# Reordering of the TensorE work within each edge-group step of the segment-reduction and MLP block

A Trainium2 kernel in raw Bass, reviewed for correctness before it was run.

## The reference

~~~python
import numpy as np
import jax
import jax.numpy as jnp
def _softmax(x, axis=-1):
    return jax.nn.softmax(x, axis=axis)
def _gelu(x):
    return jax.nn.gelu(x, approximate=True)
def _silu(x):
    return jax.nn.silu(x)
def _sigmoid(x):
    return jax.nn.sigmoid(x)
def _layernorm(x, axis=-1, eps=1e-05):
    m = jnp.mean(x, axis=axis, keepdims=True)
    v = jnp.var(x, axis=axis, keepdims=True)
    return (x - m) / jnp.sqrt(v + eps)
def _scatter_add(tgt, idx, src, axis=0):
    return tgt.at[idx].add(src)
def _segment_sum(src, seg, n):
    return jax.ops.segment_sum(src, seg, n)
kernel_name = 'mk_gnn_preln_d2_gnn_r64_64d637'
def setup_inputs(seed: int=0):
    np.random.seed(seed)
    _w = jnp.asarray
    def _rec_inputs():
        import jax
        import jax.numpy as jnp
        _gk = jax.random.key(seed)
        x = -0.0005121 + 1.001 * jax.random.normal(jax.random.fold_in(_gk, 1), (100000, 64), jnp.float32)
        src = jax.random.randint(jax.random.fold_in(_gk, 2), (50000,), 0, 100000, jnp.int32)
        dst = jax.random.randint(jax.random.fold_in(_gk, 3), (50000,), 0, 100000, jnp.int32)
        _o = jnp.argsort(dst, stable=True)
        src = src[_o]
        dst = dst[_o]
        edge_attr_32 = -5.16925e-05 + 1.00005 * jax.random.normal(jax.random.fold_in(_gk, 13), (50000, 32), jnp.float32)
        edge_weight = jax.random.uniform(jax.random.fold_in(_gk, 15), (50000,), jnp.float32, 0.0, 0.999999)
        return (x, src, dst, edge_attr_32, edge_weight)
    x, src, dst, edge_attr_32, edge_weight = _rec_inputs()
    def _L0_gnn_setup():
        import jax, jax.numpy as jnp
        import numpy as np
        N_NODES = 50000
        N_EDGES = 12500
        D_IN = 64
        D_OUT = 64
        key = jax.random.key(seed)
        k_feat, k_src, k_dst, k_ew, k_wn, k_bn, k_ws = jax.random.split(key, 7)
        feat = jax.random.normal(k_feat, (N_NODES, D_IN), dtype=jnp.float32)
        src = jax.random.randint(k_src, (N_EDGES,), 0, N_NODES, dtype=jnp.int64)
        dst = jax.random.randint(k_dst, (N_EDGES,), 0, N_NODES, dtype=jnp.int64)
        edge_weight = jax.random.uniform(k_ew, (N_EDGES,), dtype=jnp.float32)
        W_neigh = jax.random.normal(k_wn, (D_IN, D_OUT), dtype=jnp.float32) / np.sqrt(D_IN)
        b_neigh = jax.random.normal(k_bn, (D_OUT,), dtype=jnp.float32) * 0.01
        W_self = jax.random.normal(k_ws, (D_OUT, D_IN), dtype=jnp.float32) / np.sqrt(D_IN)
        return {'feat': feat, 'src': src, 'dst': dst, 'edge_weight': edge_weight, 'W_neigh': W_neigh, 'b_neigh': b_neigh, 'W_self': W_self}
    _L0_gnn_all = _L0_gnn_setup()
    _L0_gnn_in = {k: v for k, v in _L0_gnn_all.items() if k in ('W_neigh', 'b_neigh', 'W_self')}
    del _L0_gnn_all
    def _L1_gnn_setup():
        import jax, jax.numpy as jnp
        import numpy as np
        N_NODES = 100000
        N_EDGES = 50000
        EDGE_OUT = 32
        HID = 128
        NODE_OUT = 64
        N_GRAPHS = 16
        key = jax.random.key(seed)
        ks = jax.random.split(key, 9)
        x = jax.random.normal(ks[0], (N_NODES, 64), dtype=jnp.float32)
        edge_index = jax.random.randint(ks[1], (2, N_EDGES), 0, N_NODES, dtype=jnp.int64)
        edge_attr = jax.random.normal(ks[2], (N_EDGES, EDGE_OUT), dtype=jnp.float32)
        u = jax.random.normal(ks[3], (N_GRAPHS, 1), dtype=jnp.float32)
        batch = jnp.sort(jax.random.randint(ks[4], (N_NODES,), 0, N_GRAPHS, dtype=jnp.int64))
        d_in = 3 * EDGE_OUT + 1
        W1 = jax.random.normal(ks[5], (d_in, HID), dtype=jnp.float32) / np.sqrt(d_in)
        b1 = jnp.zeros((HID,), dtype=jnp.float32)
        W2 = jax.random.normal(ks[6], (HID, NODE_OUT), dtype=jnp.float32) / np.sqrt(HID)
        b2 = jnp.zeros((NODE_OUT,), dtype=jnp.float32)
        return {'x': x, 'edge_index': edge_index, 'edge_attr': edge_attr, 'u': u, 'batch': batch, 'W1': W1, 'b1': b1, 'W2': W2, 'b2': b2}
    _L1_gnn_all = _L1_gnn_setup()
    _L1_gnn_in = {k: v for k, v in _L1_gnn_all.items() if k in ('u', 'W1', 'b1', 'W2', 'b2')}
    del _L1_gnn_all
    return {'x': x, 'src': src, 'dst': dst, 'edge_attr_32': edge_attr_32, 'edge_weight': edge_weight, 'L0_gnn_W_neigh': _L0_gnn_in['W_neigh'], 'L0_gnn_b_neigh': _L0_gnn_in['b_neigh'], 'L0_gnn_W_self': _L0_gnn_in['W_self'], 'L1_gnn_u': _L1_gnn_in['u'], 'L1_gnn_W1': _L1_gnn_in['W1'], 'L1_gnn_b1': _L1_gnn_in['b1'], 'L1_gnn_W2': _L1_gnn_in['W2'], 'L1_gnn_b2': _L1_gnn_in['b2']}
def reference(x, src, dst, edge_attr_32, edge_weight, L0_gnn_W_neigh, L0_gnn_b_neigh, L0_gnn_W_self, L1_gnn_u, L1_gnn_W1, L1_gnn_b1, L1_gnn_W2, L1_gnn_b2):
    import jax
    import jax.numpy as jnp
    def _L0_gnn_ref(feat, src, dst, edge_weight, W_neigh, b_neigh, W_self):
        import jax, jax.numpy as jnp
        import numpy as np
        N_NODES = 50000
        N_EDGES = 12500
        D_IN = 64
        D_OUT = 64
        msg = feat[src] * edge_weight[:, None]
        agg = jax.ops.segment_sum(msg, dst, num_segments=feat.shape[0])
        neigh_feat = agg @ W_neigh + b_neigh
        self_feat = feat @ W_self.T
        return neigh_feat + self_feat
    def _L1_gnn_ref(x, edge_index, edge_attr, u, batch, W1, b1, W2, b2):
        import jax, jax.numpy as jnp
        import numpy as np
        N_NODES = 100000
        N_EDGES = 50000
        EDGE_OUT = 32
        HID = 128
        NODE_OUT = 64
        N_GRAPHS = 16
        N = x.shape[0]
        row = edge_index[0]
        seg_sum = jax.ops.segment_sum(edge_attr, row, num_segments=N)
        seg_max = jax.ops.segment_max(edge_attr, row, num_segments=N)
        cnt = jax.ops.segment_sum(jnp.ones((edge_attr.shape[0], 1), edge_attr.dtype), row, num_segments=N)
        seg_mean = seg_sum / jnp.maximum(cnt, 1.0)
        seg_max = jnp.where(cnt > 0, seg_max, 0.0)
        h = jnp.concatenate([seg_sum, seg_max, seg_mean, u[batch]], axis=1)
        h = jax.nn.relu(h @ W1 + b1)
        return h @ W2 + b2
    edge_index = jnp.stack([src, dst])
    batch0 = jnp.zeros((100000,), jnp.int32)
    h = jnp.maximum(_layernorm(x, axis=-1), 0.0)
    x = x + _L0_gnn_ref(h, src, dst, edge_weight, L0_gnn_W_neigh, L0_gnn_b_neigh, L0_gnn_W_self)
    h = jnp.maximum(_layernorm(x, axis=-1), 0.0)
    x = x + _L1_gnn_ref(h, edge_index, edge_attr_32, L1_gnn_u, batch0, L1_gnn_W1, L1_gnn_b1, L1_gnn_W2, L1_gnn_b2)
    return x
_drawn_inputs = setup_inputs
def setup_inputs(seed=0):
    import zlib
    import numpy as np
    out = dict(_drawn_inputs(seed))
    spreads = {'L1_gnn_b1': (0.0, 0.1), 'L1_gnn_b2': (0.0, 0.1)}
    factors = {'L0_gnn_b_neigh': 6.786}
    for name, (base, spread) in spreads.items():
        noise = np.random.default_rng([zlib.crc32(name.encode()), seed]).standard_normal(out[name].shape)
        drawn = base * np.exp(spread * noise) if base else spread * noise
        out[name] = jnp.asarray(drawn.astype(out[name].dtype))
    for name, factor in factors.items():
        out[name] = (out[name] * factor).astype(out[name].dtype)
    return out
~~~

## The kernel before

This version passed the check below.

Parts that the change does not touch are left out, as marked.

~~~python
import math
from contextlib import ExitStack
import concourse.bass as bass
from concourse import mybir
F32 = mybir.dt.float32
BF16 = mybir.dt.bfloat16
F16 = mybir.dt.float16
I32 = mybir.dt.int32
U32 = mybir.dt.uint32
ALU = mybir.AluOpType
ACT = mybir.ActivationFunctionType
AX = mybir.AxisListType.X
P = 128
GT = 8
DIGIT = 32
FLT_MAX = 3.4028234663852886e38
EPS = 1e-5
class Own:
    def __init__(self, sem, paced):
        self.sem, self.paced, self.done, self.n, self.at, self.per = sem, paced, 0, 0, None, 0
    def fold(self):
        self.done += self.n
# ... lines 23 to 42 left out
    def __call__(self, ins):
        value = self.note(ins)
        self.eng.wait_ge(self.sem, value)
        if self.paced is not None and not isinstance(value, int):
            self.eng.sem_inc(self.paced, 1)
def graph_layers(nc, x, src, dst, attr, weight, w_neigh, b_neigh, w_self, u, w1, b1, w2, b2, out):
    N, D = x.shape
    E, DE = attr.shape
    HID = w1.shape[1]
    KU = 3 * DE
    FT = E // P
    TAIL = E - FT * P
    NW = -(-N // P)
    LASTN = N - (NW - 1) * P
    NG = 2 * (-(-(FT + 1) // (2 * GT)))
    NT = NG * GT
    FG = FT // GT
    RT = FT - FG * GT
    RE = DE + 1
    PARTS = 3
    KEY = PARTS * D // 2
    RM = KEY + 1
    LANES = DIGIT * DIGIT
    assert D == 64 and DE == 32 and HID == P and 0 < TAIL < P and NW <= LANES and FG % 2 == 0
    ctx = ExitStack()
    with ctx:
        def sb(name, shape, dt=F32):
            return ctx.enter_context(nc.sbuf_tensor(name, shape, dt))
        def sem(name):
            return ctx.enter_context(nc.semaphore(name))
        def dram(name, shape, dt=F32):
            return nc.dram_tensor(name, shape, dt, kind="Internal").ap()
        ROWS = E + P + 48
# ... lines 76 to 121 left out
        CODES = ("lane", "dst", "node")
# ... lines 123 to 184 left out
        ps = [ctx.enter_context(nc.psum_tensor(f"ps{n}", [P, 512], F32)) for n in range(8)]
# ... lines 186 to 196 left out
        TRIPS = NG // 2
# ... lines 198 to 295 left out
        def rank_act(act, own, r, stage=None):
# ... lines 297 to 300 left out
            def step(g, b, count):
                own.step(g, 2 + (stage is not None))
                act.wait_ge(r["h"], g + 1)
                act.sem_inc(paced["act"], 1)
# ... lines 305 to 314 left out
                act.sem_inc(r["t_used"], 1)
                if stage is not None:
                    if isinstance(g, int) and g == 0:
                        own.skip()
                    else:
# ... lines 320 to 363 left out
        def norm_scale(dve, own, b, count, scale):
            dve.wait_ge(ln["root"], count)
            own(nc.vector.reciprocal(stat[b][:, 2, :], stat[b][:, 3, :]))
            if scale is not None:
                own(nc.vector.tensor_tensor(stat[b][:, 2, :], stat[b][:, 2, :], scale, ALU.mult))
            return nc.vector.scalar_tensor_tensor(h[b][:, :, :], xc[b][:, :, :], 0.0, wide(stat[b][:, 2, :]),
# ... lines 370 to 399 left out
        ATTR_LOADS = FG // 2 + 2
        MG = FG + 1
# ... lines 402 to 407 left out
        with nc.Block() as block:
# ... lines 409 to 564 left out
            def _(pe):
                def tally(g, b, first=False, final=False):
                    pe.wait_ge(hg["oh"], g + 1)
                    for c in range(3):
                        for k in range(GT):
                            last = nc.tensor.matmul(ps[c][0:DIGIT, 0:DIGIT], oh_hi[b][:, c, k, :], oh_lo[b][:, c, k, :],
                                                    start=(first and k == 0), stop=(final and k == GT - 1))
                    last.then_inc(hg["used"], 1)
                pe.wait_ge(made["const"], 1)
# ... lines 574 to 599 left out
        with nc.Block() as block:
# ... lines 601 to 661 left out
            def _(dve):
# ... lines 663 to 669 left out
                def step(g, b, count):
# ... lines 671 to 675 left out
                    dve.sem_inc(msg["x_used"], 1)
                    if isinstance(g, int) and g == 0:
                        for _ in range(3):
                            own.skip()
# ... lines 680 to 727 left out
                        step(i * 2 + b, b, i + 1)
                        stage_rows(act, own, idx_lane, to_lane, i * 2 + (b + 1), 1 - b, i + (b + 1))
                    own.end(FG // 2)
                step(FG, 0, FG // 2 + 1)
                own.fold()
                done = own.done
                with act.If(act.value_load(unsorted_i[0:1, 0:1], min_val=0, max_val=1) > 0):
                    rank_act(act, own, r_dst)
                    own.fold()
                with act.Else():
                    act.sem_inc(own.sem, own.done - done)
        with nc.Block() as block:
            @block.gpsimd
            def _(pool):
                own = own_waits(pool, "pool")
                scatter_rows(pool, by_node.rearrange("p t c -> (p t) c"), to_node)
            @block.sync
            def _(sp):
                sp.dma_start(rows[:, 0:FT, :], by_lane[:, 0:FT, :]).then_inc(loaded["lane"], 16)
                sp.dma_start(rows[0:TAIL, FT, :], by_lane[0:TAIL, FT, :]).then_inc(loaded["lane"], 16)
                sp.wait_ge(loaded["lane"], 32)
            @block.vector
            def _(dve):
                own = own_waits(dve, "dve")
                dve.wait_ge(loaded["lane"], 32)
                own(nc.vector.tensor_copy(code_i[:, 0:NT], rows[:, :, DE]))
                own(nc.vector.tensor_scalar(code_i[:, :], code_i[:, :], 7, None, ALU.arith_shift_right))
                digits_of(own, "node", code_i)
                rank_dve(dve, own, r_node, "node", idx_node)
            @block.tensor
            def _(pe):
                rank_pe(pe, r_node)
            @block.scalar
            def _(act):
                own = own_waits(act, "act")
                def stage(g, b, count):
                    act.wait_ge(r_node["idx"], g + 1)
                    act.sem_inc(paced["act"], 1)
                    stage_rows(act, own, idx_node, to_node, g, b, count)
                act.wait_ge(loaded["lane"], 32)
                rank_act(act, own, r_node, stage)
        QT = 4
        QG = -(-(FT + 1) // QT)
        QR = FT - (QG - 1) * QT
        q = {n: sem(f"q_{n}") for n in ("staged", "a_ps", "a_used", "s_used", "flags", "scanned", "run", "cnt_ps", "inv",
                                        "inv_ps", "u", "sums", "h_ps", "hid", "v_ps", "row")}
        v_out = [sem(f"v_out{b}") for b in range(2)]
        assert QG % 2 == 0 and QG * QT + QT <= NT
        c_ps = [ps[4][:, QT * b:QT * b + QT] for b in range(2)]
        def over_edges(eng, step):
            step(0, 0, 1)
            step(1, 1, 1)
            with eng.Fori(0, QG // 2 - 2) as i:
                for b in range(2):
                    step(i * 2 + (2 + b), b, i + 2)
            step(QG - 2, 0, QG // 2)
            step(QG - 1, 1, QG // 2)
        with nc.Block() as block:
            @block.sync
            def _(sp):
                sp.dma_start(rows[:, 0:FT, :], by_node[:, 0:FT, :]).then_inc(loaded["node"], 16)
                sp.dma_start(rows[0:TAIL, FT, :], by_node[0:TAIL, FT, :]).then_inc(loaded["node"], 16)
                sp.wait_ge(made["node_copy"], 1)
                sp.dma_start(near_f[1:P, :], node_f[0:P - 1, :]).then_inc(loaded["shift"], 16)
                sp.dma_start(near_f[0:1, 1:NT], node_f[P - 1:P, 0:NT - 1]).then_inc(loaded["shift"], 16)
                sp.wait_ge(made["sign"], 1)
                sp.dma_start(near_f[0:P - 1, :], node_f[1:P, :]).then_inc(loaded["shift"], 16)
                sp.dma_start(near_f[P - 1:P, 0:NT - 1], node_f[0:1, 1:NT]).then_inc(loaded["shift"], 16)
                def store(g, b):
                    sp.wait_ge(q["row"], g + 1)
                    sp.sem_inc(paced["sp"], 1)
                    sp.dma_start(mlp_row[bass.ds(g * (QT * P), QT * P), :].rearrange("(t p) c -> p t c", p=P),
                                 v_row[b][:, :, :]).then_inc(v_out[b], 16)
                prime(sp, v_out)
                with sp.Fori(0, QG // 2 - 1) as i:
                    for b in range(2):
                        store(i * 2 + b, b)
                store(QG - 2, 0)
                sp.wait_ge(q["row"], QG)
                sp.dma_start(mlp_row[(QG - 1) * QT * P:FT * P, :].rearrange("(t p) c -> p t c", p=P),
                             v_row[1][:, 0:QR, :]).then_inc(v_out[1], 16)
                sp.dma_start(mlp_row[FT * P:E, :], v_row[1][0:TAIL, QR, :]).then_inc(v_out[1], 16)
                sp.wait_ge(v_out[0], 16 * (QG // 2 + 1))
                sp.wait_ge(v_out[1], 16 * (QG // 2 + 2))
            @block.gpsimd
            def _(pool):
                own = own_waits(pool, "pool")
                def stage(g, b):
                    pool.wait_ge(q["a_used"], g + 1)
                    pool.sem_inc(paced["pool"], 1)
                    nc.gpsimd.tensor_copy(
                        s_st[b][:, :, :], sign_b[:, bass.ds(g * QT, QT)].unsqueeze(2).to_broadcast([P, QT, KU]))
                    own(nc.gpsimd.tensor_copy(
                        a_st[b][:, :, 0:2 * DE].rearrange("p t (n c) -> p t n c", n=2),
                        rows[:, bass.ds(g * QT, QT), 0:DE].unsqueeze(2).to_broadcast([P, QT, 2, DE])))
                    pool.sem_inc(q["staged"], 1)
                pool.wait_ge(made["keys"], 1)
                stage(0, 0)
                with pool.Fori(0, QG // 2) as i:
                    own.loop(i, 2)
                    for b in range(2):
                        stage(i * 2 + (b + 1), 1 - b)
                    own.end(QG // 2)
            @block.vector
            def _(dve):
                own = own_waits(dve, "dve")
                own(nc.vector.memset(near_f[0:1, 0:1], -3.0))
                dve.wait_ge(loaded["node"], 32)
                own(nc.vector.tensor_copy(node_f[:, :], rows[:, :, DE]))
                dve.sem_inc(made["node_copy"], 1)
                for t in (run[1], uT[1]):
                    own(nc.vector.memset(t[:, :], 0.0))
                dve.wait_ge(loaded["shift"], 32)
                own(nc.vector.tensor_tensor(near_f[:, :], near_f[:, :], node_f[:, :], ALU.is_equal))
                own(nc.vector.tensor_scalar(sign_b[:, :], near_f[:, :], 2.0, -1.0, ALU.mult, ALU.add))
                own(nc.vector.memset(near_f[:, :], -3.0))
                dve.sem_inc(made["sign"], 1)
                dve.wait_ge(loaded["shift"], 64)
                own(nc.vector.tensor_tensor(near_f[:, :], near_f[:, :], node_f[:, :], ALU.is_equal))
                own(nc.vector.tensor_scalar(key_v[:, :], node_f[:, :], 1.0, None, ALU.add))
                own(nc.vector.tensor_tensor(near_f[:, :], near_f[:, :], key_v[:, :], ALU.mult))
                own(nc.vector.tensor_tensor(key_v[:, :], node_f[:, :], near_f[:, :], ALU.subtract))
                dve.sem_inc(made["keys"], 1)
                def mean(g, b, g1):
                    dve.wait_ge(q["inv_ps"], g1)
                    own(nc.vector.tensor_tensor(uT[b][2 * DE:KU, :], run[b][0:DE, :], ps[5][0:DE, :], ALU.mult))
                    dve.sem_inc(q["u"], 1)
                def row_value(g, b, g1, count):
                    dve.wait_ge(q["v_ps"], g1)
                    dve.wait_ge(v_out[b], count * 16)
                    nc.vector.tensor_copy(v_row[b][:, :, KEY], key_v[:, bass.ds(g * QT, QT)])
                    return own.note(nc.vector.tensor_tensor(
                        sq[:, 0:QT, :], ps[6 + b][:, 0:QT * D].rearrange("p (k c) -> p k c", c=D),
                        c0b[:, :].unsqueeze(1).to_broadcast([P, QT, D]), ALU.subtract))
                def row_parts(b, valued):
                    dve.wait_ge(own.sem, valued)
                    split(own, v_row[b][:, :, :], sq[:, 0:QT, :], rest[:, 0:QT, :]).then_inc(q["row"], 1)
                def step(g, b, count):
                    own.step(g, 8)
                    first = isinstance(g, int) and g == 0
                    c = 1 - b
                    dve.wait_ge(q["flags"], g + 1)
                    own(nc.vector.tensor_tensor_scan(run[b][:, :], keep[b][:, :], aT[b][:, :], run[c][:, 511:512],
                                                     ALU.mult, ALU.add))
                    dve.sem_inc(q["run"], 1)
                    if first:
                        own.skip()
                    else:
                        mean(g - 1, c, g)
                    maxed = own.note(nc.vector.tensor_tensor_scan(
                        uT[b][DE:2 * DE, :], cut[b][DE:2 * DE, :], aT[b][DE:2 * DE, :], uT[c][DE:2 * DE, 511:512],
                        ALU.min, ALU.max))
                    early = isinstance(g, int) and g < 2
                    if early:
                        own.skip()
                    else:
                        valued = row_value(g - 2, b, g - 1, count - 1)
                    dve.wait_ge(own.sem, maxed)
                    dve.sem_inc(q["scanned"], 1)
                    dve.wait_ge(q["cnt_ps"], g + 1)
                    own(nc.vector.reciprocal(inv[b][:, :], c_ps[b]))
                    dve.sem_inc(q["inv"], 1)
                    if early:
                        for _ in range(3):
                            own.skip()
                    else:
                        row_parts(b, valued)
                own.fold()
                over_edges(dve, step)
                own.steps_end(QG)
                mean(QG - 1, 1, QG)
                for b in range(2):
                    row_parts(b, row_value(QG - 2 + b, b, QG - 1 + b, QG // 2))
            @block.tensor
            def _(pe):
                def transposes(g, b):
                    pe.wait_ge(q["staged"], g + 1)
                    pe.wait_ge(q["s_used"], g + 1)
                    for k in range(QT):
                        nc.tensor.matmul(ps[0][0:KU, P * k:P * k + P], a_st[b][:, k, :], ident[:, :], start=True, stop=True)
                    for k in range(QT):
                        last = nc.tensor.matmul(ps[1][0:KU, P * k:P * k + P], s_st[b][:, k, :], identb[:, :],
                                                start=True, stop=True)
                    last.then_inc(q["a_ps"], 1)
                def hidden(g, b, g1):
                    pe.wait_ge(q["u"], g1)
                    pe.wait_ge(q["sums"], g1)
                    nc.tensor.matmul(ps[2 + b][:, :], w1_sb[:, :], uT[b][:, :], start=True, stop=True).then_inc(q["h_ps"], 1)
                def outer(g, b, g1):
                    pe.wait_ge(q["hid"], g1)
                    for k in range(QT):
                        last = nc.tensor.matmul(ps[6 + b][:, D * k:D * k + D], hid[b][:, P * k:P * k + P], w2_sb[:, :],
                                                start=True, stop=True)
                    last.then_inc(q["v_ps"], 1)
                def step(g, b, count):
                    pe.wait_ge(q["run"], g + 1)
                    for k in range(QT):
                        last = nc.tensor.matmul(c_ps[b][:, k:k + 1], run[b][2 * DE:2 * DE + 1, P * k:P * k + P],
                                                ones[2 * DE:2 * DE + 1, 0:1], start=True, stop=True)
                    last.then_inc(q["cnt_ps"], 1)
                    if not (isinstance(g, int) and g < 2):
                        outer(g - 2, b, g - 1)
                    if not (isinstance(g, int) and g == 0):
                        hidden(g - 1, 1 - b, g)
                    pe.wait_ge(q["inv"], g + 1)
                    for k in range(QT):
                        last = nc.tensor.matmul(ps[5][0:DE, P * k:P * k + P], inv[b][:, k:k + 1].to_broadcast([P, DE]),
                                                ident[:, :], start=True, stop=True)
                    last.then_inc(q["inv_ps"], 1)
                    if not (isinstance(g, int) and g == QG - 1):
                        transposes(g + 2, b)
                transposes(0, 0)
                transposes(1, 1)
                over_edges(pe, step)
                outer(QG - 2, 0, QG - 1)
                hidden(QG - 1, 1, QG)
                outer(QG - 1, 1, QG)
            @block.scalar
            def _(act):
                own = own_waits(act, "act")
                act.sem_inc(q["a_used"], 2)
                act.sem_inc(q["s_used"], 1)
                act.sem_inc(q["scanned"], 2)
                def evacuate(g, b):
                    act.wait_ge(q["a_ps"], g + 1)
                    act.sem_inc(paced["act"], 1)
                    act.wait_ge(q["scanned"], g + 1)
                    act.sem_inc(paced["act"], 1)
                    nc.scalar.activation(aT[b][:, :], ps[0][0:KU, :], ACT.Copy)
                    nc.scalar.activation(keep[b][:, :], ps[1][0:KU, :], ACT.Relu)
                    own(nc.scalar.activation(cut[b][DE:2 * DE, :], ps[1][DE:2 * DE, :], ACT.Copy, scale=FLT_MAX))
                    act.sem_inc(q["flags"], 1)
                    act.sem_inc(q["s_used"], 1)
                    act.sem_inc(q["a_used"], 1)
                def relu(g, b, g1):
                    act.wait_ge(q["h_ps"], g1)
                    act.sem_inc(paced["act"], 1)
                    own(nc.scalar.activation(hid[b][:, :], ps[2 + b][:, :], ACT.Relu, bias=hbias[:, :]))
                    act.sem_inc(q["hid"], 1)
                def sums(g, b):
                    act.wait_ge(q["run"], g + 1)
                    act.sem_inc(paced["act"], 1)
                    own(nc.scalar.activation(uT[b][0:DE, :], run[b][0:DE, :], ACT.Copy))
                    act.sem_inc(q["sums"], 1)
                def step(g, b, count):
                    own.step(g, 3)
                    sums(g, b)
                    if isinstance(g, int) and g == 0:
                        own.skip()
                    else:
                        relu(g - 1, 1 - b, g)
                    if isinstance(g, int) and g == QG - 1:
                        own.skip()
                    else:
                        evacuate(g + 2, b)
                evacuate(0, 0)
                evacuate(1, 1)
                own.fold()
                over_edges(act, step)
                own.steps_end(QG)
                relu(QG - 1, 1, QG)
        RING = 4
        WG = -(-NW // GT)
        WF = (N // P) // GT
        WR = N // P - WF * GT
        MEAN = -(-E * P // N)
        CH = min(P, -(-(MEAN + 4 * math.isqrt(MEAN)) // 32) * 32)
        OWN_CHUNKS = 5
        ACT_CHUNKS = GT - OWN_CHUNKS
        AHEAD = RING - 1
        assert WF == WG - 1 and (WG - 2) % RING == 0
        tables = (message, mlp_row)
        def in_rows(at, shape, dt=F32):
            size = shape[0] * shape[1] * (shape[2] if len(shape) > 2 else 1)
            flat = rows[:, :, :].rearrange("p t c -> p (t c)")[:, at:at + size]
            if dt == BF16:
                flat = flat.bitcast(BF16)
            if len(shape) == 2:
                return flat.rearrange("p (k c) -> p k c", k=shape[0])
            return flat.rearrange("p (n k c) -> p n k c", n=shape[0], k=shape[1])
        XW, MW = GT * D, 2 * GT * RM
        x_in = [in_rows(b * XW, (GT, D)) for b in range(RING)]
        y = [in_rows((RING + b) * XW, (GT, D)) for b in range(RING)]
        chunk = [in_rows(2 * RING * XW + b * MW, (2, GT, RM)) for b in range(RING)]
        parts = [in_rows(2 * RING * XW + b * MW, (2, GT, RM), BF16) for b in range(RING)]
        assert 2 * RING * XW + RING * MW <= NT * RE
        w = {n: sem(f"win_{n}") for n in ("x_short", "rows_used", "biased", "pick0", "pick1", "h", "hT_ps", "hT", "o_ps", "y")}
        x_loaded = [sem(f"win_x_loaded{b}") for b in range(RING)]
        rows_loaded = [sem(f"win_rows_loaded{b}") for b in range(RING)]
        own_loaded = [sem(f"win_own_loaded{b}") for b in range(RING)]
        stored = [sem(f"win_stored{b}") for b in range(RING)]
        def over_windows(eng, step, before=2, after=0):
            for g in range(before):
                step(g, g % RING, g // RING + 1)
            with eng.Fori(0, (WG - before - after) // RING) as i:
                for j in range(before, before + RING):
                    step(i * RING + j, j % RING, i + (j // RING + 1))
            for g in range(WG - after, WG):
                step(g, g % RING, g // RING + 1)
        def nodes_of(table, g):
            return table[bass.ds(g * (GT * P), GT * P), :].rearrange("(k p) c -> p k c", p=P)
        def last_nodes(table):
            return (table[WF * GT * P:(WF * GT + WR) * P, :].rearrange("(k p) c -> p k c", p=P), table[N - N % P:N, :])
        with nc.Block() as block:
            @block.sync
            def _(sp):
                at = [sp.alloc_register(f"at{k}") for k in range(GT)]
                def step(g, b, count):
                    sp.reg_load(at, starts[0:1, 0, bass.ds(g * GT, GT)])
                    sp.wait_ge(ln["centred"], g + (MG + 1 - RING))
                    sp.sem_inc(paced["sp"], 1)
                    sp.wait_ge(w["biased"], g + 1)
                    sp.sem_inc(paced["sp"], 1)
                    if isinstance(g, int) and g == WG - 1:
                        full, short = last_nodes(x)
                        sp.dma_start(x_in[b][0:N % P, WR, :], short).then_inc(w["x_short"], 16)
                        sp.wait_ge(w["x_short"], 16)
                        sp.dma_start(x_in[b][:, 0:WR, :], full).then_inc(x_loaded[b], 16)
                    else:
                        sp.dma_start(x_in[b][:, :, :], nodes_of(x, g)).then_inc(x_loaded[b], 16)
                    sp.wait_ge(w["rows_used"], g + 1)
                    sp.sem_inc(paced["sp"], 1)
                    for k in range(GT):
                        sp.dma_start(chunk[b][0:CH, 0, k, :], message[bass.ds(sp.snap(at[k]), CH), :]).then_inc(rows_loaded[b], 16)
                over_windows(sp, step, 1, 1)
            @block.gpsimd
            def _(pool):
                at = [pool.alloc_register(f"own_at{k}") for k in range(OWN_CHUNKS)]
                pool.sem_inc(w["biased"], RING)
                def load(g, b):
                    k0 = GT - OWN_CHUNKS
                    pool.reg_load(at, starts[0:1, 1, bass.ds(g * GT + k0, OWN_CHUNKS)])
                    pool.wait_ge(w["rows_used"], g + 1)
                    pool.sem_inc(paced["pool"], 1)
                    for k in range(OWN_CHUNKS):
                        pool.dma_start(chunk[b][0:CH, 1, k0 + k, :], mlp_row[bass.ds(pool.snap(at[k]), CH), :]).then_inc(own_loaded[b], 16)
                def step(g, b, count):
                    if not (isinstance(g, int) and g + AHEAD >= WG):
                        load(g + AHEAD, (b + AHEAD) % RING)
                    pool.wait_ge(x_loaded[b], count * 16)
                    pool.sem_inc(paced["pool"], 1)
                    pool.wait_ge(stored[b], count * 16)
                    pool.sem_inc(paced["pool"], 1)
                    nc.gpsimd.tensor_tensor(y[b][:, :, :], x_in[b][:, :, :], biasb[:, :].unsqueeze(1).to_broadcast([P, GT, D]),
                                            ALU.add).then_inc(w["biased"], 1)
                for g in range(AHEAD):
                    load(g, g)
                over_windows(pool, step, 0, 2 + RING)
            @block.vector
            def _(dve):
                own = own_waits(dve, "dve")
                def finish(g, b, g1):
                    dve.wait_ge(w["o_ps"], g1)
                    dve.wait_ge(w["biased"], g1 + RING)
                    nc.vector.tensor_tensor(y[b][:, :, :], y[b][:, :, :], ps[4 + b][:, :].rearrange("p (k c) -> p k c", c=D),
                                            ALU.add).then_inc(w["y"], 1)
                def one_hot(n, c):
                    nc.vector.tensor_tensor(pick[c][0:CH, n, :, :], iota_n[0:CH, :].unsqueeze(1).to_broadcast([CH, GT, P]),
                                            near[c][0:CH, n, :].unsqueeze(2).to_broadcast([CH, GT, P]),
                                            ALU.is_equal).then_inc(w[f"pick{n}"], 1)
                def step(g, b, count):
                    own.step(g, 4)
                    c = b % 2
                    dve.wait_ge(x_loaded[b], count * 16)
                    norm_centre(own, c, x_in[b])
                    dve.wait_ge(rows_loaded[b], count * (16 * (2 * GT - OWN_CHUNKS)))
                    dve.wait_ge(own_loaded[b], count * (16 * OWN_CHUNKS))
                    own(nc.vector.tensor_tensor(
                        near[c][0:CH, :, :], chunk[b][0:CH, :, :, KEY],
                        first_of[0:CH, bass.ds(g * GT, GT)].unsqueeze(1).to_broadcast([CH, 2, GT]), ALU.subtract))
                    one_hot(0, c)
                    norm_sum(dve, c, g + (MG + 1))
                    if not (isinstance(g, int) and g < 2):
                        finish(g - 2, (b - 2) % RING, g - 1)
                    one_hot(1, c)
                    norm_scale(dve, own, c, g + (MG + 1), None).then_inc(w["h"], 1)
                own.fold()
                over_windows(dve, step)
                own.steps_end(WG)
                for g in (WG - 2, WG - 1):
                    finish(g, g % RING, g + 1)
            @block.tensor
            def _(pe):
                pe.sem_inc(w["rows_used"], RING)
                def selves(g, b):
                    pe.wait_ge(w["hT"], g + 1)
                    for k in range(4):
                        last = nc.tensor.matmul(ps[4 + b][:, P * k:P * k + P], hT[b % 2][:, k, :], wsT2[:, :],
                                                start=False, stop=(k == 3))
                    last.then_inc(w["o_ps"], 1)
                def step(g, b, count):
                    for n in range(2):
                        if n == 1 and not (isinstance(g, int) and g == 0):
                            selves(g - 1, (b - 1) % RING)
                        pe.wait_ge(w[f"pick{n}"], g + 1)
                        for k in range(GT):
                            for part in range(PARTS):
                                last = nc.tensor.matmul(
                                    ps[4 + b][:, D * k:D * k + D], pick[b % 2][0:CH, n, k, :], parts[b][0:CH, n, k, D * part:D * part + D],
                                    start=(n == 0 and k == 0 and part == 0), stop=False)
                    last.then_inc(w["rows_used"], 1)
                    pe.wait_ge(w["h"], g + 1)
                    transpose_h(pe, b % 2, w["hT_ps"])
                over_windows(pe, step)
                selves(WG - 1, (WG - 1) % RING)
            @block.scalar
            def _(act):
                prime(act, stored)
                def store(g, b, g1):
                    act.wait_ge(w["y"], g1)
                    act.sem_inc(paced["act"], 1)
                    if isinstance(g, int) and g == WG - 1:
                        full, short = last_nodes(out)
                        act.dma_start(full, y[b][:, 0:WR, :]).then_inc(stored[b], 16)
# ... lines 1142 to 1151 left out
                def step(g, b, count):
                    norm_square(act, b % 2, g + (MG + 1))
                    norm_root(act, b % 2, g + (MG + 1))
                    if not (isinstance(g, int) and g + AHEAD >= WG):
                        load(g + AHEAD, (b + AHEAD) % RING)
                    if not (isinstance(g, int) and g < 2):
                        store(g - 2, (b - 2) % RING, g - 1)
                    act.wait_ge(w["hT_ps"], g + 1)
# ... lines 1160 to 1233 left out
_INS = ['x', 'src', 'dst', 'edge_attr_32', 'edge_weight', 'L0_gnn_W_neigh', 'L0_gnn_b_neigh', 'L0_gnn_W_self',
        'L1_gnn_u', 'L1_gnn_W1', 'L1_gnn_b1', 'L1_gnn_W2', 'L1_gnn_b2']
_OUTS = [((100000, 64), 'float32')]
def kernel(**inputs):
# ... lines 1238 to 1243 left out
    for name in _INS:
        a = _np.ascontiguousarray(inputs[name])
        arrays[f"in_{name}_dram"] = a
        args.append(nc.dram_tensor(f"in_{name}_dram", a.shape, _mybir.dt.from_np(a.dtype), kind="ExternalInput").ap())
    for i, (shape, dtype) in enumerate(_OUTS):
        dt = _mybir.dt.from_np(_np.dtype(dtype))
        args.append(nc.dram_tensor(f"out_{i}_dram", shape, dt, kind="ExternalOutput").ap())
# ... lines 1251 to 1254 left out
~~~

## The change

In the block that runs the segment scans and the two-layer MLP over edge groups, TensorE now issues the second-layer matmuls of group g-2 after the matmuls that spread the reciprocal counts of group g. The aim is to get `hidden` and the `ps[5]` broadcast out earlier, so that VectorE's `mean` and ScalarE's `relu` are fed sooner. `outer` then fills the time before the next transposes. The arithmetic, buffers and semaphores stay the same; only the order on TensorE's queue changes.

~~~diff
--- before.py
+++ after.py
@@ -924,17 +924,17 @@
                     for k in range(QT):
                         last = nc.tensor.matmul(c_ps[b][:, k:k + 1], run[b][2 * DE:2 * DE + 1, P * k:P * k + P],
                                                 ones[2 * DE:2 * DE + 1, 0:1], start=True, stop=True)
                     last.then_inc(q["cnt_ps"], 1)
-                    if not (isinstance(g, int) and g < 2):
-                        outer(g - 2, b, g - 1)
                     if not (isinstance(g, int) and g == 0):
                         hidden(g - 1, 1 - b, g)
                     pe.wait_ge(q["inv"], g + 1)
                     for k in range(QT):
                         last = nc.tensor.matmul(ps[5][0:DE, P * k:P * k + P], inv[b][:, k:k + 1].to_broadcast([P, DE]),
                                                 ident[:, :], start=True, stop=True)
                     last.then_inc(q["inv_ps"], 1)
+                    if not (isinstance(g, int) and g < 2):
+                        outer(g - 2, b, g - 1)
                     if not (isinstance(g, int) and g == QG - 1):
                         transposes(g + 2, b)
                 transposes(0, 0)
                 transposes(1, 1)
~~~

## The check

The check is the build for the chip, then a run in the instruction-level simulator with its race detector on. The run must end, and the outputs must be finite and agree with the reference within bounds. The ways it can end:

A. it passes
B. a data race: two accesses to the same memory (SBUF, PSUM or DRAM) that nothing orders, a PSUM bank conflict among them
C. a semaphore race: a wait that different increments can meet, or an increment or clear that is not ordered with a wait and can change what the wait sees
D. deadlock or hang: instructions wait on each other for ever, whether the build finds the cycle, the simulator stops, or the run times out
E. NaN or inf turns up in an output or on the way
F. wrong values: finite, but they differ from the reference by more than the check allows
G. a read of memory that was never written or still holds another tile's data, or an access out of bounds
H. the build refuses the kernel: no space, an operand or instruction that the hardware rules do not allow, or a check of the builder such as low-precision accumulation
I. the chip stops the program with an error

## The review, before the run

The change touches only TensorE's `step` in the edge block. With E = 50000, FT = 390 and TAIL = 80, so QG = 98. Steps 0 and 1 are unrolled, 48 loop trips cover 2..97 less the last two, and 96 and 97 are unrolled. Steps 0 and 1 never call `outer`, so their order is unchanged. Step 2 is the first to differ.

**Cross-engine order of `v_ps` and `inv` (highest risk).** TensorE's step g now runs as follows:
- wait `run` >= g+1, counts, inc `cnt_ps`
- `hidden(g-1)`
- `pe.wait_ge(q["inv"], g + 1)`, `ps[5]` matmuls, inc `inv_ps`
- `outer(g-2)`, inc `v_ps` to g-1
- `transposes(g+2)`

VectorE's step g runs as follows:
- wait `flags`, scan, inc `run`
- `mean(g-1)`, which waits `inv_ps` >= g
- max scan
- `valued = row_value(g - 2, b, g - 1, count - 1)`, whose first line is `dve.wait_ge(q["v_ps"], g1)` with g1 = g-1
- wait `cnt_ps`, then `own(nc.vector.reciprocal(inv[b][:, :], c_ps[b]))` and `dve.sem_inc(q["inv"], 1)`

VectorE therefore raises `inv` to g+1 only after `v_ps` has reached g-1. TensorE now raises `v_ps` to g-1 only after `inv` has reached g+1. Each wait stands ahead of the increment the other needs.

**Numbers at g = 2.**
- After steps 0 and 1, `inv` = 2, `inv_ps` = 2 and `v_ps` = 0.
- VectorE gets `flags` >= 3 from `evacuate(2)` in ScalarE's step 0. It scans and raises `run` to 3. `mean(1)` passes on `inv_ps` >= 2 and raises `u` to 2.
- The max scan issues, and then VectorE waits for `v_ps` >= 1.
- TensorE passes `run` >= 3 and raises `cnt_ps` to 3. It runs `hidden(1)` on `u` >= 2 and `sums` >= 2, then waits for `inv` >= 3.
- `outer(0, 0, 1)`, the only source of `v_ps` = 1, sits behind that wait. The reciprocal that gives `inv` = 3 sits behind VectorE's wait.

Nothing shown primes `v_ps`. ScalarE primes only `a_used`, `s_used` and `scanned`, and `prime(sp, v_out)` concerns the stores. The skip tests do not help: `early` and `g < 2` are both false from step 2 on.

**The other engines cannot break it.** ScalarE completes `sums(2)` and `relu(1)`, then `evacuate(4)` waits for `a_ps` >= 5, which needs TensorE's `transposes(4)`. GpSimd then waits on `a_used`, and SyncE waits on `row`.

In the old order `outer(0)` came before the `inv` wait and needed only `hid` >= 1. That comes from `relu(0)` in ScalarE's step 1, after `hidden(0)` in TensorE's step 1, so the loop was open.

**Buffers, had it run.**
- `ps[6 + b]`: `outer` writes it and `row_value` reads it behind `v_ps`. The rewrite two steps later follows `run` >= g+1, which comes after VectorE's earlier read. Safe.
- `hid[b]`: `relu(g-1)` writes the other parity from `outer(g-2)`. The rewrite by `relu(g)` waits for `hidden(g)` in TensorE's step g+1, after `outer(g-2)`. Safe.
- `ps[2 + b]`: `hidden(g-1)` rewrites the bank read by `relu(g-3)`. TensorE's step g-1 ran `outer(g-3)`, which waited for `hid` >= g-2. Safe.
- `ps[5]`: `mean(g-1)` reads it in VectorE's step g before `inv` is raised. TensorE waits for that `inv` before rewriting. Safe.
- `ps[0]` and `ps[1]`: guarded by `s_used`, unchanged.

**Counts.** Each semaphore still gets the same total number of increments: `v_ps` 98, `h_ps` 98, `inv_ps` 98. Only the position differs. The tail, `outer(QG-2)`, `hidden(QG-1)`, `outer(QG-1)`, is unchanged.

**Numerics, shapes and build rules.** Operands, start flags and shapes are the same, so no wrong values, NaN or refusal follow from the move. A build that does not follow manual semaphore cycles would let this through, and the simulator would then find every engine waiting.

The place that deserves least trust is the move of `outer` behind `pe.wait_ge(q["inv"], g + 1)`, set against `row_value` standing before the reciprocal in VectorE's step.

Chances: A 2%, B 1%, C 1%, D 95%, E 0%, F 0%, G 0%, H 1%, I 0%.

Forecast: D.

## The result

The version deadlocked.

~~~text
DeadlockException: Deadlock detected!
simulate(): machine quiescent with 21 timeline(s) still parked — deadlock:
  core 0 I-2617: parked on SemWait { wait: SyncWait { sync_type: semaphore, id: 217, ant_name: Some("q_row"), wait_mode: sem_ge_reg, wait_value: None, wait_reg: Some("SP_tmp_2614") }, receive_overhead_ns: 0 }
  core 0 I-2690: parked on SemWait { wait: SyncWait { sync_type: semaphore, id: 204, ant_name: Some("q_a_used"), wait_mode: sem_ge_reg, wait_value: None, wait_reg: Some("Pool_tmp_2687") }, receive_overhead_ns: 8 }
  core 0 I-3067: parked on DeviceAcquire { device: Engine { engine: PE, component: WAIT_STAGE }, role: OTHER, parts: DeviceParts { mask: 65535, mode: 0 } }
  core 0 I-3067: parked on SemWait { wait: SyncWait { sync_type: semaphore, id: 210, ant_name: Some("q_inv"), wait_mode: sem_ge_reg, wait_value: None, wait_reg: Some("PE_tmp_3054") }, receive_overhead_ns: 29 }
  core 0 I-3068: parked on DeviceAcquire { device: Engine { engine: PE, component: WAIT_STAGE }, role: OTHER, parts: DeviceParts { mask: 65535, mode: 0 } }
  core 0 I-3069: parked on DeviceAcquire { device: Engine { engine: PE, component: WAIT_STAGE }, role: OTHER, parts: DeviceParts { mask: 65535, mode: 0 } }
  core 0 I-3070: parked on DeviceAcquire { device: Engine { engine: PE, component: WAIT_STAGE }, role: OTHER, parts: DeviceParts { mask: 65535, mode: 0 } }
  core 0 I-3072: parked on DeviceAcquire { device: Engine { engine: PE, component: WAIT_STAGE }, role: OTHER, parts: DeviceParts { mask: 65535, mode: 0 } }
  core 0 I-3280: parked on SemWait { wait: SyncWait { sync_type: semaphore, id: 203, ant_name: Some("q_a_ps"), wait_mode: sem_ge_reg, wait_value: None, wait_reg: Some("Activation_tmp_3277") }, receive_overhead_ns: 4 }
  core 0 I-6276: parked on SemWait { wait: SyncWait { sync_type: semaphore, id: 216, ant_name: Some("q_v_ps"), wait_mode: sem_ge_reg, wait_value: None, wait_reg: Some("DVE_tmp_2803") }, receive_overhead_ns: 11 }
  Core 0: PE waits for DVE, DVE waits for PE.
  The program has branches, so an instruction said to be still to come may never run.
  Core 0: PE is stuck at I-3067 (Matmult, kernel.py:932): q_inv (Sem210) is 2 and must be >= 3. DVE I-2828 (EventSemaphore, just before kernel.py:387) would add 1, but comes 8 instructions after I-6276, where DVE is stuck; 3 more instructions would add to it.
  Core 0: DVE is stuck at I-6276 (FusedRegOps, just before kernel.py:858): q_v_ps (Sem216) is 0 and must be >= 1. PE I-3077 (Matmult, kernel.py:919) would add 1, but comes 8 instructions after I-3067, where PE is stuck; 5 more instructions would add to it.
[cut]
~~~

## The repair

A later version passed the same check. Against the failing version:

~~~diff
--- before.py
+++ after.py
@@ -872,27 +872,28 @@
                     dve.sem_inc(q["run"], 1)
                     if first:
                         own.skip()
                     else:
                         mean(g - 1, c, g)
                     maxed = own.note(nc.vector.tensor_tensor_scan(
                         uT[b][DE:2 * DE, :], cut[b][DE:2 * DE, :], aT[b][DE:2 * DE, :], uT[c][DE:2 * DE, 511:512],
                         ALU.min, ALU.max))
                     early = isinstance(g, int) and g < 2
+                    dve.wait_ge(q["cnt_ps"], g + 1)
+                    inverted = own.note(nc.vector.reciprocal(inv[b][:, :], c_ps[b]))
+                    dve.wait_ge(own.sem, maxed)
+                    dve.sem_inc(q["scanned"], 1)
+                    dve.wait_ge(own.sem, inverted)
+                    dve.sem_inc(q["inv"], 1)
                     if early:
                         own.skip()
                     else:
                         valued = row_value(g - 2, b, g - 1, count - 1)
-                    dve.wait_ge(own.sem, maxed)
-                    dve.sem_inc(q["scanned"], 1)
-                    dve.wait_ge(q["cnt_ps"], g + 1)
-                    own(nc.vector.reciprocal(inv[b][:, :], c_ps[b]))
-                    dve.sem_inc(q["inv"], 1)
                     if early:
                         for _ in range(3):
                             own.skip()
                     else:
                         row_parts(b, valued)
                 own.fold()
                 over_edges(dve, step)
                 own.steps_end(QG)
                 mean(QG - 1, 1, QG)
~~~

## Which parts matter

Each of these was run through the same check:

- only the part of the repair at lines 881 to 881 (from `if early:`) of the failing version: was refused by the build ("AssertionError: (9, 8) /   line 902, in _: over_edges(dve, step) /   line 779, in over_edges: step(1, 1, 1)")
- only the part of the repair at lines 885 to 889 (from `dve.wait_ge(own.sem, maxed)`) of the failing version: was refused by the build ("AssertionError: (7, 8) /   line 891, in _: over_edges(dve, step) /   line 779, in over_edges: step(1, 1, 1)")

## Why

**The cycle.** It lies between TensorE's new order and VectorE's order, which the change did not touch and which passed with TensorE's old order.

On TensorE, step g reads in this order:
- the count matmuls, raising `cnt_ps`
- `hidden(g - 1, 1 - b, g)`
- `pe.wait_ge(q["inv"], g + 1)` and the `ps[5]` matmuls
- `outer(g - 2, b, g - 1)`, whose `last.then_inc(q["v_ps"], 1)` is the only source of `v_ps`

On VectorE, step g reads in this order:
- the first scan, raising `run`
- `mean(g - 1, c, g)`
- the max scan
- `valued = row_value(g - 2, b, g - 1, count - 1)`, which opens with `dve.wait_ge(q["v_ps"], g1)`
- the wait for `cnt_ps`, the reciprocal, and `dve.sem_inc(q["inv"], 1)`

On each engine the waiter stands before the increment that the other engine needs. TensorE waits for `inv` >= g+1 ahead of raising `v_ps` to g-1. VectorE waits for `v_ps` >= g-1 ahead of raising `inv` to g+1.

**The numbers.** Steps 0 and 1 skip both `outer` and `row_value`, so `inv` reaches 2 and `v_ps` stays 0. Step 2, the first trip of the loop, is the first to use both. The tool reports exactly this. For TensorE, `q_inv (Sem210) is 2 and must be >= 3`, at the matmul of line 932. For VectorE, `q_v_ps (Sem216) is 0 and must be >= 1`, with the increment eight instructions after the stuck matmul.

The other parked engines are consequences:
- ScalarE waits in `evacuate(4)` for `a_ps` >= 5; four groups of transposes have run, and the fifth is behind the stuck matmul.
- GpSimd waits on `a_used`, which `evacuate` raises.
- SyncE waits on `row`, which VectorE's `row_parts` first raises in step 2.

**The repair.** It leaves TensorE's new order alone and moves VectorE's `cnt_ps` wait, reciprocal and `dve.sem_inc(q["inv"], 1)` ahead of `row_value`. Raising `inv` to g+1 no longer needs `v_ps` >= g-1. The TensorE wait that now stands last before the reciprocal is `cnt_ps` >= g+1, which TensorE raises before its `inv` wait. TensorE then reaches `outer`, and `v_ps` arrives. This removes the cycle; it does not merely quiet the check.

`own.note` and the separate `dve.wait_ge(own.sem, inverted)` keep the reciprocal's completion ahead of the `inv` increment. They let the reciprocal be issued before the wait for `maxed`.

By the code, moving `dve.sem_inc(q["scanned"], 1)` and its wait is not needed against the cycle. `outer(g-2)` needs `hid` from ScalarE's step g-1. The latest evacuation ahead of that `relu` is `evacuate(g)`, which needs `scanned` only from VectorE's steps up to g-2. A version leaving those two lines after `row_value` was not run.

**The runs of parts.** Neither half says anything about the deadlock, because the build refused both. `own.step(g, 8)` declares eight counted operations per step. The inserted lines alone add a second reciprocal, `AssertionError: (9, 8)`. The deleted lines alone remove the only one, `AssertionError: (7, 8)`. They show that the two halves form one move.

**Another cure.** Putting `outer` back before the `inv` wait gives the earlier version, which passed. Which of the two passing orders is faster, the evidence does not settle.

## On a chip

The same cycle would hang a chip: the two engines run separate instruction streams that meet only at semaphores, and the Trainium skill's "Debugging Trainium Hangs" lists an unsatisfiable set of semaphore waits as a kernel-level cause of hangs. Its TensorE page says matmuls start and complete in program order, with only weight loads pulled ahead, so `outer` cannot overtake the stuck matmul. This rests on those pages and the code; no run on a chip is shown.

## The review in hindsight

The review was right, and the deciding step was to write TensorE's and VectorE's step g as two ordered lists, and to see that `v_ps` and `inv` each stood behind the other's wait. Working it out at g = 2 gave the very values in the tool's message: `inv` at 2 with 3 wanted, `v_ps` at 0 with 1 wanted. It also closed the escape routes, noting that nothing shown primes `v_ps` and that the skip tests are false from step 2. Its account of ScalarE, `evacuate(4)` waiting for `a_ps` >= 5, agrees with the parked `q_a_ps` wait.

One slip is real but harmless: "48 loop trips cover 2..97 less the last two". `eng.Fori(0, QG // 2 - 2)` with QG = 98 makes 47 trips, two steps each, covering steps 2 to 95, with 96 and 97 unrolled after. The forecast did not depend on that number.

## What to carry to other kernels

When work is moved past a wait on one engine, list every semaphore the moved work raises, and find where the consumer waits for it. If that consumer's wait stands before the increment that the crossed wait needs, and wants the very value that the moved work raises in that step, the move closes a cycle even though every total still balances. Check the first step in which no skip test applies, since unrolled early steps can run cleanly. To cure it, either undo the move or bring the other engine's increment, together with the work it signals, ahead of its wait; both orders passed here.
